# A change to a kernel

A Trainium2 kernel in Tile for eight cores. Each change is traced through the code before it is run; then its result is given, and at the end why.

## The inputs

From the reference program:

~~~python
kernel_name = 'mk_prb_d1_jaxref_r4_e89807'
_drawn_inputs = setup_float32
def setup_float32(seed: int=0):
    np.random.seed(seed)
    _w = jnp.asarray
    def _L0_attn_setup():
        import jax, jax.numpy as jnp
        import numpy as np
        B, T, D, H, R = (1, 1024, 256, 16, 64)
        HD = D // H
        STD = 0.02
        def _low_rank_proj(x, a, b):
            mid = jnp.einsum('btd,hdr->bhtr', x, a)
            return jnp.einsum('bhtr,hrd->bhtd', mid, b)
        key = jax.random.key(0)
        ks = jax.random.split(key, 8)
        return {'hidden_states': jax.random.normal(ks[0], (B, T, D), jnp.float32), 'q_a': STD * jax.random.normal(ks[1], (H, D, R), jnp.float32), 'q_b': STD * jax.random.normal(ks[2], (H, R, HD), jnp.float32), 'k_a': STD * jax.random.normal(ks[3], (H, D, R), jnp.float32), 'k_b': STD * jax.random.normal(ks[4], (H, R, HD), jnp.float32), 'v_w': STD * jax.random.normal(ks[5], (D, D), jnp.float32), 'v_b': jnp.zeros((D,), jnp.float32), 'o_w': STD * jax.random.normal(ks[6], (D, D), jnp.float32), 'o_b': jnp.zeros((D,), jnp.float32)}
    _L0_attn_in = _L0_attn_setup()
    def _L0_ffn_setup():
        import jax, jax.numpy as jnp
        import numpy as np
        N_EXPERT_CAPACITY = 2
        key = jax.random.key(0)
        k1, k2, k3, k4 = jax.random.split(key, 4)
        B, S, D, E, F = (8, 256, 256, 8, 512)
        x = jax.random.normal(k1, (B, S, D), dtype=jnp.float32)
        choice_w = jax.random.uniform(k2, (E, D), dtype=jnp.float32, minval=-1.0, maxval=1.0) * (1.0 / np.sqrt(D))
        w1 = jax.random.uniform(k3, (E, D, F), dtype=jnp.float32, minval=-1.0, maxval=1.0) * (1.0 / np.sqrt(D))
        w2 = jax.random.uniform(k4, (E, F, D), dtype=jnp.float32, minval=-1.0, maxval=1.0) * (1.0 / np.sqrt(F))
        return {'x': x, 'choice_w': choice_w, 'w1': w1, 'w2': w2}
    _L0_ffn_in = _L0_ffn_setup()
    _d = {'L0_attn_hidden_states': _L0_attn_in['hidden_states'], 'L0_attn_q_a': _L0_attn_in['q_a'], 'L0_attn_q_b': _L0_attn_in['q_b'], 'L0_attn_k_a': _L0_attn_in['k_a'], 'L0_attn_k_b': _L0_attn_in['k_b'], 'L0_attn_v_w': _L0_attn_in['v_w'], 'L0_attn_v_b': _L0_attn_in['v_b'], 'L0_attn_o_w': _L0_attn_in['o_w'], 'L0_attn_o_b': _L0_attn_in['o_b'], 'L0_ffn_choice_w': _L0_ffn_in['choice_w'], 'L0_ffn_w1': _L0_ffn_in['w1'], 'L0_ffn_w2': _L0_ffn_in['w2']}
    _x0 = _d['L0_attn_hidden_states']
    _d['L0_attn_hidden_states'] = jax.random.normal(jax.random.fold_in(jax.random.key(0), 1), (16, 512, 256), dtype=_x0.dtype)
    del _x0
    return _d
def setup_float32(seed=0):
    import zlib
    import numpy as np
    out = dict(_drawn_inputs(seed))
    spreads = {'L0_attn_v_b': (0.0, 0.292), 'L0_attn_o_b': (0.0, 0.1)}
    factors = {'L0_attn_q_a': 8.0,
     'L0_attn_q_b': 8.0,
     'L0_attn_k_a': 8.0,
     'L0_attn_k_b': 8.0,
     'L0_attn_v_w': 4.8}
    for name, (base, spread) in spreads.items():
        noise = np.random.default_rng([zlib.crc32(name.encode()), seed]).standard_normal(out[name].shape)
        drawn = base * np.exp(spread * noise) if base else spread * noise
        out[name] = jnp.asarray(drawn.astype(out[name].dtype))
    for name, factor in factors.items():
        out[name] = (out[name] * factor).astype(out[name].dtype)
    return out
def setup_inputs():
    return {k: jnp.asarray(v).astype(jnp.bfloat16) for k, v in setup_float32(0).items()}
~~~

## The kernel

This version passes the check below. Parts that the changes do not touch are left out, as marked.

~~~python
import concourse.bass as bass
import concourse.tile as tile
from concourse import mybir
from concourse.masks import make_identity
F32 = mybir.dt.float32
BF = mybir.dt.bfloat16
I32 = mybir.dt.int32
ACT = mybir.ActivationFunctionType
ALU = mybir.AluOpType
AX = mybir.AxisListType
CORES = ("core_a", "core_b", "hbm")
SHIFT = 26.0
def input_shard_spec():
    return {"L0_attn_hidden_states": (CORES, None, None)}
def kernel(tc, ins, outs):
    nc = tc.nc
    V, A, G, PE, SY = nc.vector, nc.scalar, nc.gpsimd, nc.tensor, nc.sync
    x = ins["L0_attn_hidden_states"]
    out = outs[0]
    NB = 2
    with (
        tc.sbuf_pool(name="cst", bufs=1) as cst,
        tc.sbuf_pool(name="wrk", bufs=2) as wrk,
        tc.sbuf_pool(name="ptp", bufs=20) as ptp,
        tc.psum_pool(name="psc", bufs=2) as psc,
        tc.psum_pool(name="psm", bufs=2) as psm,
        tc.psum_pool(name="psy", bufs=1) as psy,
        tc.tile_pool(name="drm", bufs=1, space=bass.MemoryType.DRAM) as drm,
    ):
        def sb(shape, dt, name):
            return cst.tile(shape, dt, name=name)
        early_cm = tc.sbuf_pool(name="early", bufs=1)
        early = early_cm.__enter__()
        def eb(shape, dt, name):
            return early.tile(shape, dt, name=name)
        def mps(shape, dt, name="mps"):
            return psm.tile(shape, dt, name=name, tag="mps")
        x_sb = sb([128, 8, 256], BF, "x_sb")
        qa = eb([128, 32, 64], BF, "qa")
        ka = eb([128, 32, 64], BF, "ka")
        qb = eb([128, 16, 16], BF, "qb")
        kb = eb([128, 16, 16], BF, "kb")
        vw = eb([128, 2, 256], BF, "vw")
        ow = sb([128, 2, 256], BF, "ow")
        cw = eb([8, 256], BF, "cw")
        vb = sb([128, 2], BF, "vb")
        ob = sb([128, 256], BF, "ob")
        w1 = sb([128, 8, 2, 512], BF, "w1")
        w2 = sb([128, 8, 4, 256], BF, "w2")
        xv = x[:, :, :].rearrange("b (t p) d -> p (b t) d", p=128)
        kav = ins["L0_attn_k_a"][:, :, :].flatten().rearrange("(p j r) -> p j r", p=128, j=32)
        qav = ins["L0_attn_q_a"][:, :, :].flatten().rearrange("(p j r) -> p j r", p=128, j=32)
        SY.dma_start(out=x_sb[:, 0:4], in_=xv[:, 0:4])
        SY.dma_start(out=ka[0:64], in_=kav[0:64])
        SY.dma_start(out=qa[0:64], in_=qav[0:64])
        SY.dma_start(out=x_sb[:, 4:8], in_=xv[:, 4:8])
        for (t_, n_) in ((kb, "L0_attn_k_b"), (qb, "L0_attn_q_b")):
            src = ins[n_][:, :, :].rearrange("h r e -> r h e")
            for hh in range(2):
                SY.dma_start(out=t_[64 * hh : 64 * hh + 64], in_=src)
        SY.dma_start(out=cw[:], in_=ins["L0_ffn_choice_w"][:, :])
        SY.dma_start(out=ka[64:128], in_=kav[64:128])
        SY.dma_start(out=qa[64:128], in_=qav[64:128])
        SY.dma_start(out=vw[:], in_=ins["L0_attn_v_w"][:, :].rearrange("(a p) i -> p a i", p=128))
        SY.dma_start(out=ow[:], in_=ins["L0_attn_o_w"][:, :].rearrange("(a p) i -> p a i", p=128))
        with nc.allow_non_contiguous_dma(reason="512-byte bias vector"):
            SY.dma_start(out=vb[:], in_=ins["L0_attn_v_b"][:].rearrange("(a p) -> p a", p=128))
        SY.dma_start(out=ob[:], in_=ins["L0_attn_o_b"][:].partition_broadcast(128))
        for e in range(8):
            SY.dma_start(out=w1[:, e], in_=ins["L0_ffn_w1"][e].rearrange("(p h) f -> p h f", h=2))
        SY.dma_start(out=w2[:, 0:4], in_=ins["L0_ffn_w2"][0:4].rearrange("e (a p) d -> p e a d", p=128))
        SY.dma_start(out=w2[:, 4:8], in_=ins["L0_ffn_w2"][4:8].rearrange("e (a p) d -> p e a d", p=128))
        ident = sb([128, 128], BF, "ident")
        make_identity(nc, ident[:])
        ip_i = sb([128, 1], I32, "ip_i")
        G.iota(ip_i[:], pattern=[[0, 1]], base=0, channel_multiplier=1)
        tmp_i = sb([128, 1], I32, "tmp_i")
        maskO = sb([128, 1], F32, "maskO")
        maskE = sb([128, 1], F32, "maskE")
        shb = sb([128, 1], F32, "shb")
        G.memset(shb[:], -SHIFT)
        warm = sb([128, 1], F32, "warm")
        A.activation(warm[:], shb[:], ACT.Exp)
        vpad = sb([128, NB * 4, 16, 32], BF, "vpad")
        V.memset(vpad[:], 0.0)
        identf = sb([128, 128], F32, "identf")
        make_identity(nc, identf[:])
        ones = sb([128, 128], BF, "ones")
        G.memset(ones[:], 1.0)
        onespad = sb([128, 4, 32], BF, "onespad")
        G.memset(onespad[:], 0.0)
        for i in range(4):
            G.memset(onespad[:, i, 8 * i : 8 * i + 8], 1.0)
        iota_p = sb([128, 1], F32, "iota_p")
        row_i = eb([128, 128], I32, "row_i")
        G.iota(row_i[:], pattern=[[1, 128]], base=1, channel_multiplier=0)
        iota_row = sb([128, 128], BF, "iota_row")
        tmp_i2 = sb([128, 1], I32, "tmp_i2")
        c1 = sb([128, 1], F32, "c1")
        bd_i = eb([128, 128], I32, "bd_i")
        G.iota(bd_i[:], pattern=[[1, 128]], base=128, channel_multiplier=-1)
        bd_i2 = eb([128, 128], I32, "bd_i2")
        bd = sb([128, 128], BF, "bd")
        st = sb([128, 8, 6], F32, "st")
        mv = sb([128, 8, 2], F32, "mv")
        rstd = sb([128, 8], F32, "rstd")
        xn = sb([128, 8, 256], BF, "xn")
# ... lines 108 to 110 left out
        def stats(i):
            V.bn_stats(st[:, i], x_sb[:, i])
            V.bn_aggr(mv[:, i], st[:, i])
        def newton(b):
            bs = slice(4 * b, 4 * b + 4)
            V.tensor_scalar(va[:, bs], mv[:, bs, 1], 1e-5, None, ALU.add)
            yield
            V.tensor_scalar(si[:, bs], va[:, bs].bitcast(I32), 1, None, ALU.logical_shift_right)
            yield
            V.tensor_scalar(rstd[:, bs].bitcast(I32), si[:, bs], -1.0, float(0x5F3759DF), ALU.mult, ALU.add)
            yield
            for _ in range(3):
                V.tensor_tensor(sq[:, bs], rstd[:, bs], rstd[:, bs], ALU.mult)
                yield
                V.scalar_tensor_tensor(sq[:, bs], sq[:, bs], -0.5, va[:, bs], ALU.mult, ALU.mult)
                yield
                V.scalar_tensor_tensor(rstd[:, bs], sq[:, bs], 1.5, rstd[:, bs], ALU.add, ALU.mult)
                yield
        def dsl(ap2, H):
            return ap2.rearrange("p (m h) -> p h m", h=2)[:, H]
        xT = eb([128, 2, 1024], BF, "xT")
        xnT = sb([128, 2, 1024], BF, "xnT")
        def xpose(src, dst, b, e0, e1):
            tp = mps([128, 2, 512], BF)
            for i in range(4):
                for H in range(2):
                    PE.transpose(tp[:, H, 128 * i : 128 * i + 128], dsl(src[:, b * 4 + i], H), ident[:])
            sl = slice(512 * b, 512 * b + 512)
            if e0 is e1 is A:
                A.copy(dst[:, :, sl], tp[:])
            else:
                for H, e in enumerate((e0, e1)):
                    if e is A:
                        A.copy(dst[:, H, sl], tp[:, H])
                    else:
                        V.tensor_copy(dst[:, H, sl], tp[:, H])
        WT = {}
        aTs = {}
        def w_xpose(nm, g):
            a_ = ka if nm == "k" else qa
            ps = slice(64 * g, 64 * g + 64)
            tp = psc.tile([128, 16, 64], BF, name="tp", tag="sc")
            aT = eb([128, 64, 16], BF, f"aT{nm}{g}")
            for jh in range(2):
                for jj in range(8 * jh, 8 * jh + 8):
                    PE.transpose(tp[:, jj], a_[ps, 2 * jj : 2 * jj + 2, :].rearrange("p a r -> p (a r)"), ident[ps, ps])
                A.copy(aT[:, :, 8 * jh : 8 * jh + 8], tp[:, 8 * jh : 8 * jh + 8].rearrange("p j d -> p d j"))
            aTs[nm, g] = aT
        def w_fold(nm, g, tags, eng):
            b_ = kb if nm == "k" else qb
            aT = aTs[nm, g]
            for H in range(2):
                wp = psy.tile([128, 128], F32, name="wp", tag=tags[H]) if tags else mps([128, 128], F32)
                for h in range(8):
                    PE.matmul(
                        wp[:, 16 * h : 16 * h + 16],
                        lhsT=aT[64 * H : 64 * H + 64, 8 * h : 8 * h + 8, :].rearrange("r d j -> r (d j)"),
                        rhs=b_[64 * H : 64 * H + 64, 8 * g + h, :],
                        start=True, stop=True,
                    )
                w_ = sb([128, 128], BF, f"W{nm}{g}{H}")
                if eng is A:
                    A.copy(w_[:], wp[:])
                else:
                    V.tensor_copy(w_[:], wp[:])
                WT[nm, g, H] = w_
        qT = sb([128, 2, 1024], BF, "qT")
        kE = sb([128, 2, 1024], BF, "kE")
        kO = sb([128, 2, 1024], BF, "kO")
        def proj_qk(b, g, qeng=None):
            for nm in ("k", "q"):
                pp = mps([128, 512], F32)
                for H in range(2):
                    PE.matmul(pp[:], lhsT=WT[nm, g, H][:], rhs=xnT[:, H, 512 * b : 512 * b + 512], start=(H == 0), stop=(H == 1))
                sl = slice(512 * b, 512 * b + 512)
                if nm == "q":
                    if qeng is A:
                        A.copy(qT[:, g, sl], pp[:])
                    else:
                        V.tensor_copy(qT[:, g, sl], pp[:])
                else:
                    kt = wrk.tile([128, 512], BF, name="kt")
                    A.copy(kt[:], pp[:])
                    V.tensor_scalar(kE[:, g, sl], kt[:], maskE[:], None, ALU.mult)
                    V.tensor_scalar(kO[:, g, sl], kt[:], maskO[:], None, ALU.mult)
        vT = sb([128, 2, 256], BF, "vT")
        def proj_v(b):
            for s2 in range(2):
                pp = mps([128, 2, 256], F32)
                for s in range(2):
                    t = b * 4 + s2 * 2 + s
                    for H in range(2):
                        PE.matmul(pp[:, s], lhsT=xnT[:, H, 128 * t : 128 * t + 128], rhs=vT[:, H], start=(H == 0), stop=(H == 1))
                t0 = b * 4 + s2 * 2
                src = pp[:].rearrange("p s (hp par e) -> p (s hp) par e", par=2, e=16)
# ... lines 206 to 213 stand in the diff
            for i in range(4):
                stats(i)
            xpose(x_sb, xT, 0, A, A)
            w_xpose("k", 0)
            n0 = newton(0)
            for _ in range(3):
                next(n0)
            V.tensor_scalar(tmp_i[:], ip_i[:], 16, None, ALU.bitwise_and)
            next(n0)
            V.tensor_scalar(maskO[:], tmp_i[:], 16.0, None, ALU.is_equal)
            next(n0)
            V.tensor_scalar(maskE[:], tmp_i[:], 0.0, None, ALU.is_equal)
            next(n0)
            V.tensor_scalar(tmp_i2[:], ip_i[:], 4, None, ALU.logical_shift_right)
            next(n0)
            V.tensor_scalar(c1[:], tmp_i2[:], 1.0, None, ALU.add)
            next(n0)
            V.tensor_scalar(bd_i2[:], bd_i[:], 15, None, ALU.bitwise_and)
            next(n0)
            V.tensor_scalar(bd[:], bd_i2[:], 0.0, None, ALU.is_equal)
            for _ in n0:
                pass
            w_xpose("q", 0)
            w_fold("k", 0, "YL", A)
            for i in range(4):
                V.tensor_scalar(xn[:, i], x_sb[:, i], mv[:, i, 0:1], rstd[:, i : i + 1], ALU.subtract, ALU.mult)
            xpose(x_sb, xT, 1, A, A)
            w_fold("q", 0, "YL", A)
            stats(4)
            stats(5)
            xpose(xn, xnT, 0, A, V)
            stats(6)
            stats(7)
            tpc = lps([128, 2, 8], BF)
            for H in range(2):
                PE.transpose(tpc[:, H], dsl(cw[:], H), ident[0:8, 0:8])
            V.tensor_copy(cwT[:], tpc[:])
            proj_qk(0, 0, A)
            rp = lps([128, 9, 8], F32)
            for H in range(2):
                PE.matmul(rp[:, 8], lhsT=ones[:], rhs=cwT[:, H], start=(H == 0), stop=(H == 1))
            for i in range(8):
                for H in range(2):
                    PE.matmul(rp[:, i], lhsT=xT[:, H, 128 * i : 128 * i + 128], rhs=cwT[:, H], start=(H == 0), stop=(H == 1))
            for _ in newton(1):
                pass
        yu = sb([128, 2, NB, 512], BF, "yu")
# ... lines 261 to 307 stand in the diff
                            h = g * 8 + 2 * r + par
                            first = j == 0 and par == 0 and (not isL or g == 0)
                            last = j == 3 and par == 1 and (not isL or g == 1)
                            PE.matmul(
                                dst[32 * r : 32 * r + 32, 128 * j : 512],
                                lhsT=onespad[:, 2 * g + par] if isL else vpad[:, b * 4 + j, h],
# ... lines 314 to 324 stand in the diff
            rl = wrk.tile([128, 4, 16], F32, name="rl")
            V.reciprocal(rl[:], ltp[:].rearrange("p t (c k) -> p t c k", k=8)[:, :, :, 0])
# ... lines 327 to 431 stand in the diff
                    oh[:, t],
                    iota_row[:, None, :].to_broadcast([128, 8, 128]),
# ... lines 434 to 501 stand in the diff
        y = lb([128, 8, 2, 256], BF, "y")
        outv = out[:, :, :].rearrange("(r b) (t p) d -> b t p r d", b=2, p=128)
        with tc.collective(replica_groups=[list(range(8))], shared_outs=[w1[:], qT[:], kE[:], kO[:], xnT[:]], sems=8) as cc:
            for b in range(NB):
                for eh in range(2):
                    yp = psc.tile([128, 4, 256], F32, name="yp", tag="sc")
                    for e4 in range(4):
                        e = eh * 4 + e4
                        for f in range(4):
                            PE.matmul(yp[:, e4], lhsT=hTs[e][:, f, 128 * b : 128 * b + 128], rhs=w2[:, e, f], start=(f == 0), stop=(f == 3))
                    for e4 in range(4):
                        e = eh * 4 + e4
                        g_ = gsb[:, b * 8 + e : b * 8 + e + 1]
                        A.activation(y[:, e, b], yp[:, e4], ACT.Copy, scale=g_)
                for t in range(4):
                    i = b * 4 + t
                    op = mps([128, 256], F32)
                    PE.matmul(op[:], lhsT=ident[:], rhs=x_sb[:, i], start=True, stop=False)
                    for g in range(2):
                        PE.matmul(op[:], lhsT=yT[:, g, b, 128 * t : 128 * t + 128], rhs=owT[:, g], start=False, stop=False)
                    for e in range(8):
                        PE.matmul(op[:], lhsT=ohT[:, b * 8 + e, 128 * t : 128 * t + 128], rhs=y[:, e, b], start=False, stop=(e == 7))
                    V.tensor_tensor(mine[i][:], op[:], bias[:], ALU.add)
                    inc = cc.remote_dma_broadcast_einops(every[i], mine[i][:], remote_sem=cc.sems[i], repeat="R p f -> S p R f")
                    cc.wait_inc(cc.sems[i], inc, acquire=[every[i]])
                    SY.dma_start(out=outv[b, t], in_=every[i])
        late_cm.__exit__(None, None, None)
~~~

## The check

Each version is built for the chip and then run in the instruction-level simulator with its race detector on. The run must end, and the outputs must be finite and agree with the reference within bounds. A version can fail by a data race, a semaphore race, a deadlock, NaN or inf, wrong values, a read of memory that it has not written, or a refusal by the build. The simulator fills memory that was never written with NaN and refuses most reads of bytes that still belong to an earlier tile. Tile gives a tile its slot at its first write; tiles of one tag take their slots in the order in which the code first writes them, while other ready work may be reordered; a deadlock over slots is found when the kernel is built.

## Change 1, to the kernel above

~~~diff
--- before.py
+++ after.py
@@ -206,8 +206,7 @@
                 dst = vpad[:, t0 : t0 + 2].rearrange("p s (hp par) w -> p (s hp) (par w)", par=2)
                 for par in range(2):
                     V.tensor_copy(dst[:, :, par * 48 : par * 48 + 16], src[:, :, par])
-        def lps(shape, dt):
-            return psy.tile(shape, dt, name="lps", tag="L")
+        lps = mps
         cwT = sb([128, 2, 8], BF, "cwT")
         sew = sb([128, 8], F32, "sew")
         with tc.manual_schedule(engines={mybir.EngineType.PE, mybir.EngineType.Activation, mybir.EngineType.DVE}):
@@ -261,47 +260,56 @@
         yT = sb([128, 2, NB, 512], BF, "yT")
         pts = {}
         Ls = {}
-        def quad(b, g, qd):
+        us = {}
+        late_cm = tc.sbuf_pool(name="late", bufs=1, reuse_waits="tile")
+        def lb(shape, dt, name):
+            return late.tile(shape, dt, name=name)
+        units = [(b, g, qd, kind) for b in range(NB) for g in range(2) for qd in range(2) for kind in range(5)]
+        def score(i):
+            b, g, qd, kind = units[i]
             rr = (2 * qd, 2 * qd + 1)
-            for kind in range(5):
-                u = psc.tile([128, 2, 512], F32, name="u", tag="sc")
-                pt = ptp.tile([128, 2, 512], BF, name="pt")
-                if kind < 2:
-                    items = [(0, kind, 0)]
-                elif kind < 4:
-                    items = [(0, kind - 2, 1), (384, kind - 2, 3)]
-                else:
-                    items = [(0, 0, 2), (256, 1, 2)]
-                for c0, par, j in items:
-                    kk = kE if par == 0 else kO
-                    n = 512 - 128 * j
-                    for bank in range(2):
-                        r = rr[bank]
-                        PE.matmul(
-                            u[:, bank, c0 : c0 + n],
-                            lhsT=kk[32 * r : 32 * r + 32, g, 512 * b + 128 * j : 512 * b + 128 * j + 128],
-                            rhs=qT[32 * r : 32 * r + 32, g, 512 * b + 128 * j : 512 * b + 512],
-                            start=True, stop=True, skip_group_check=True,
-                        )
-                        pts[b, g, r, par, j] = (pt, bank, c0)
-                A.activation(pt[:], u[:], ACT.Exp, bias=shb[:], scale=0.25)
-                if kind < 2:
-                    aps = [(pt[:, :, 0:128], [[0, 2], [1, 128]])]
-                elif kind < 4:
-                    aps = [(pt[:, :, 0:128], [[0, 2], [1, 128]]), (pt[:, :, 384:512], [[0, 2], [1, 128]])]
-                else:
-                    blk = pt[:].rearrange("p a (c t) -> p a c t", c=2)[:, :, :, 0:128]
-                    aps = [(blk, [[0, 2], [0, 2], [1, 128]])]
-                for blk, pat in aps:
-                    G.affine_select(out=blk, in_=blk, pattern=pat, compare_op=ALU.is_ge, fill=0.0, base=0, channel_multiplier=-1)
+            u = psc.tile([128, 2, 512], F32, name="u", tag="sc")
+            pt = ptp.tile([128, 2, 512], BF, name="pt")
+            us[i] = u, pt
+            if kind < 2:
+                items = [(0, kind, 0)]
+            elif kind < 4:
+                items = [(0, kind - 2, 1), (384, kind - 2, 3)]
+            else:
+                items = [(0, 0, 2), (256, 1, 2)]
+            for c0, par, j in items:
+                kk = kE if par == 0 else kO
+                n = 512 - 128 * j
+                for bank in range(2):
+                    r = rr[bank]
+                    PE.matmul(
+                        u[:, bank, c0 : c0 + n],
+                        lhsT=kk[32 * r : 32 * r + 32, g, 512 * b + 128 * j : 512 * b + 128 * j + 128],
+                        rhs=qT[32 * r : 32 * r + 32, g, 512 * b + 128 * j : 512 * b + 512],
+                        start=True, stop=True, skip_group_check=True,
+                    )
+                    pts[b, g, r, par, j] = (pt, bank, c0)
+        def expo(i):
+            u, pt = us.pop(i)
+            kind = units[i][3]
+            A.activation(pt[:], u[:], ACT.Exp, bias=shb[:], scale=0.25)
+            if kind < 2:
+                aps = [(pt[:, :, 0:128], [[0, 2], [1, 128]])]
+            elif kind < 4:
+                aps = [(pt[:, :, 0:128], [[0, 2], [1, 128]]), (pt[:, :, 384:512], [[0, 2], [1, 128]])]
+            else:
+                blk = pt[:].rearrange("p a (c t) -> p a c t", c=2)[:, :, :, 0:128]
+                aps = [(blk, [[0, 2], [0, 2], [1, 128]])]
+            for blk, pat in aps:
+                G.affine_select(out=blk, in_=blk, pattern=pat, compare_op=ALU.is_ge, fill=0.0, base=0, channel_multiplier=-1)
         def av(b, g):
             if g == 0:
                 Ls[b] = psy.tile([128, 512], F32, name="L", tag="L")
             L = Ls[b]
             Y = psy.tile([128, 512], F32, name="Y", tag="Y")
-            for dst, isL in ((Y, 0), (L, 1)):
-                for j in range(4):
-                    for par in range(2):
+            for j in range(4):
+                for par in range(2):
+                    for dst, isL in ((Y, 0), (L, 1)):
                         for r in range(4):
                             pt, bank, c0 = pts[b, g, r, par, j]
                             n = 512 - 128 * j
@@ -314,11 +322,15 @@
                                 rhs=pt[:, bank, c0 : c0 + n],
                                 start=first, stop=last, skip_group_check=True,
                             )
+                    if (j, par) != (3, 1):
+                        yield
             V.tensor_copy(yu[:, g, b], Y[:])
+            yield
         def norm(b):
             L = Ls[b]
             Lsb = wrk.tile([128, 512], F32, name="Lsb")
             A.copy(Lsb[:], L[:])
+            yield
             ltp = mps([128, 4, 128], F32)
             for t in range(4):
                 PE.transpose(ltp[:, t], Lsb[:, 128 * t : 128 * t + 128], identf[:])
@@ -327,105 +339,145 @@
             rlb = wrk.tile([128, 4, 2, 4, 2, 16], BF, name="rlb")
             for t in range(4):
                 for g in range(2):
-                    G.tensor_copy(
+                    V.tensor_copy(
                         rlb[:, t, g],
                         rl[:, t].rearrange("p (r g c) -> p g r c", r=4, g=2)[:, g][:, :, :, None].to_broadcast([128, 4, 2, 16]),
                     )
+            yield
+            yield
             for g in range(2):
                 R = mps([128, 512], F32)
                 for t in range(4):
                     PE.matmul(R[:, 128 * t : 128 * t + 128], lhsT=rlb[:, t, g].rearrange("p r c e -> p (r c e)"), rhs=ident[:], start=True, stop=True)
                 V.tensor_tensor(yT[:, g, b], yu[:, g, b], R[:], ALU.mult)
-        tpv = mps([128, 4, 128], BF)
-        for H in range(2):
-            for a in range(2):
-                PE.transpose(tpv[:, H * 2 + a], dsl(vw[:, a], H), ident[:])
-        V.tensor_copy(vT[:].rearrange("p h (a o) -> p (h a) o", a=2), tpv[:])
-        quad(0, 0, 0)
-        V.tensor_copy(sew[:], rp[:, 8])
+                yield
+        def g_vT():
+            tpv = mps([128, 4, 128], BF)
+            for H in range(2):
+                for a in range(2):
+                    PE.transpose(tpv[:, H * 2 + a], dsl(vw[:, a], H), ident[:])
+            yield
+            V.tensor_copy(vT[:].rearrange("p h (a o) -> p (h a) o", a=2), tpv[:])
+        def g_w(nm):
+            a_, b_ = (ka, kb) if nm == "k" else (qa, qb)
+            ps = slice(64, 128)
+            tp = mps([128, 16, 64], BF)
+            aT = eb([128, 64, 16], BF, f"aT{nm}1")
+            for jh in range(2):
+                for jj in range(8 * jh, 8 * jh + 8):
+                    PE.transpose(tp[:, jj], a_[ps, 2 * jj : 2 * jj + 2, :].rearrange("p a r -> p (a r)"), ident[ps, ps])
+                yield
+                A.copy(aT[:, :, 8 * jh : 8 * jh + 8], tp[:, 8 * jh : 8 * jh + 8].rearrange("p j d -> p d j"))
+            yield
+            aTs[nm, 1] = aT
+            w_fold(nm, 1, None, V)
+            yield
+        def g_proj_v(b):
+            for s2 in range(2):
+                pp = mps([128, 2, 256], F32)
+                for s in range(2):
+                    t = b * 4 + s2 * 2 + s
+                    for H in range(2):
+                        PE.matmul(pp[:, s], lhsT=xnT[:, H, 128 * t : 128 * t + 128], rhs=vT[:, H], start=(H == 0), stop=(H == 1))
+                t0 = b * 4 + s2 * 2
+                src = pp[:].rearrange("p s (hp par e) -> p (s hp) par e", par=2, e=16)
+                dst = vpad[:, t0 : t0 + 2].rearrange("p s (hp par) w -> p (s hp) (par w)", par=2)
+                for par in range(2):
+                    V.tensor_copy(dst[:, :, par * 48 : par * 48 + 16], src[:, :, par])
+                yield
+        def g_proj_qk(b, g):
+            sl = slice(512 * b, 512 * b + 512)
+            for nm in ("k", "q"):
+                pp = mps([128, 512], F32)
+                for H in range(2):
+                    PE.matmul(pp[:], lhsT=WT[nm, g, H][:], rhs=xnT[:, H, sl], start=(H == 0), stop=(H == 1))
+                yield
+                if nm == "q":
+                    V.tensor_copy(qT[:, g, sl], pp[:])
+                else:
+                    kt = wrk.tile([128, 512], BF, name="kt")
+                    A.copy(kt[:], pp[:])
+                    V.tensor_scalar(kE[:, g, sl], kt[:], maskE[:], None, ALU.mult)
+                    V.tensor_scalar(kO[:, g, sl], kt[:], maskO[:], None, ALU.mult)
+        def g_xnT1():
+            tp = mps([128, 2, 512], BF)
+            for i in range(4):
+                for H in range(2):
+                    PE.transpose(tp[:, H, 128 * i : 128 * i + 128], dsl(xn[:, 4 + i], H), ident[:])
+            yield
+            A.copy(xnT[:, 0, 512:1024], tp[:, 0])
+            V.tensor_copy(xnT[:, 1, 512:1024], tp[:, 1])
         lg = eb([128, 8, 8], F32, "lg")
         t1 = eb([128, 8, 8], F32, "t1")
         m8 = sb([128, 8], F32, "m8")
-        V.tensor_tensor(t1[:], mv[:, :, 0:1].to_broadcast([128, 8, 8]), sew[:, None, :].to_broadcast([128, 8, 8]), ALU.mult)
-        V.tensor_tensor(lg[:], rp[:, 0:8], t1[:], ALU.subtract)
-        V.tensor_tensor(lg[:], lg[:], rstd[:, :, None].to_broadcast([128, 8, 8]), ALU.mult)
-        V.tensor_reduce(m8[:], lg[:], AX.X, ALU.max)
-        V.tensor_tensor(lg[:], lg[:], m8[:, :, None].to_broadcast([128, 8, 8]), ALU.subtract)
-        A.activation(lg[:], lg[:], ACT.Exp)
         s8 = sb([128, 8], F32, "s8")
-        V.tensor_reduce(s8[:], lg[:], AX.X, ALU.add)
-        V.reciprocal(s8[:], s8[:])
         prob = eb([128, 8, 8], F32, "prob")
-        V.tensor_tensor(prob[:], lg[:], s8[:, :, None].to_broadcast([128, 8, 8]), ALU.mult)
         probh = sb([128, 8, 8], BF, "probh")
-        V.tensor_scalar(probh[:], prob[:], 0.5, None, ALU.mult)
         prep = eb([128, 4, 8, 2, 8], F32, "prep")
-        pv = prob[:].rearrange("p (b t) e -> p t b e", b=2)
-        for t in range(4):
-            V.tensor_copy(prep[:, t], pv[:, t][:, None].to_broadcast([128, 8, 2, 8]))
-        vps = lps([128, 512], F32)
-        for t in range(4):
-            PE.transpose(vps[:, 128 * t : 128 * t + 128], prep[:, t].rearrange("p r b e -> p (r b e)"), identf[:])
         VV = eb([128, 512], F32, "VV")
-        V.tensor_copy(VV[:], vps[:])
         lo = sb([128, 1], F32, "lo")
         thr = sb([128, 1], F32, "thr")
+        base = sb([128, 1], F32, "base")
         cnt = sb([128, 1], F32, "cnt")
         ind = sb([128, 1], BF, "ind")
         junk = eb([128, 512], BF, "junk")
-        w = 1.0 / 9.0
-        V.memset(lo[:], 0.0)
-        V.tensor_scalar(thr[:], c1[:], w, lo[:], ALU.mult, ALU.add)
-        NIT = 8
-        base = sb([128, 1], F32, "base")
-        for it in range(NIT):
-            V.tensor_scalar(junk[:], VV[:], thr[:], None, ALU.is_ge, ALU.add, accum_out=cnt[:])
-            V.tensor_scalar(ind[:], cnt[:], 127.5, None, ALU.is_ge)
-            npz = lps([128, 1], F32)
-            PE.matmul(npz[:], lhsT=bd[:], rhs=ind[:], start=True, stop=True)
-            if it < NIT - 1:
-                V.tensor_scalar(base[:], c1[:], w / 9.0, lo[:], ALU.mult, ALU.add)
-                V.scalar_tensor_tensor(thr[:], npz[:], w, base[:], ALU.mult, ALU.add)
-            V.scalar_tensor_tensor(lo[:], npz[:], w, lo[:], ALU.mult, ALU.add)
-            w = w / 9.0
         msk = eb([128, 512], F32, "msk")
-        V.tensor_scalar(msk[:], VV[:], lo[:], None, ALU.is_ge)
         cum = eb([128, 512], F32, "cum")
         zer = eb([128, 512], BF, "zer")
-        G.memset(zer[:], 0.0)
-        V.tensor_tensor_scan(cum[:], msk[:], zer[:], 0.0, ALU.add, ALU.add)
         pos = eb([128, 512], BF, "pos")
-        V.tensor_tensor(pos[:], cum[:], msk[:], ALU.mult)
+        posT = sb([128, 4, 16], BF, "posT")
         posd = drm.tile([16, 512], BF, name="posd")
-        SY.dma_start(out=posd[:], in_=pos[0:16])
-        ptps = lps([128, 4, 128], BF)
-        for t in range(4):
-            PE.transpose(ptps[:, t], pos[:, 128 * t : 128 * t + 128], ident[:])
-        posT = sb([128, 4, 16], BF, "posT")
-        V.tensor_copy(posT[:], ptps[:, :, 0:16])
-        V.tensor_scalar(iota_p[:], ip_i[:], 1.0, None, ALU.add)
-        V.tensor_copy(iota_row[:], row_i[:])
-        proj_v(0)
-        w_xpose("k", 1)
-        w_fold("k", 1, None, V)
-        w_xpose("q", 1)
-        w_fold("q", 1, None, V)
-        proj_qk(0, 1)
-        quad(0, 0, 1)
-        for i in range(4, 8):
-            G.tensor_scalar(xn[:, i], x_sb[:, i], mv[:, i, 0:1], rstd[:, i : i + 1], ALU.subtract, ALU.mult)
-        xpose(xn, xnT, 1, A, V)
-        quad(0, 1, 0)
-        av(0, 0)
-        proj_qk(1, 0)
-        early_cm.__exit__(None, None, None)
-        late_cm = tc.sbuf_pool(name="late", bufs=1, reuse_waits="tile")
-        late = late_cm.__enter__()
-        def lb(shape, dt, name):
-            return late.tile(shape, dt, name=name)
-        xin = lb([128, 2, 8, 2, 128], BF, "xin")
+        def g_router():
+            V.tensor_copy(sew[:], rp[:, 8])
+            V.tensor_tensor(t1[:], mv[:, :, 0:1].to_broadcast([128, 8, 8]), sew[:, None, :].to_broadcast([128, 8, 8]), ALU.mult)
+            V.tensor_tensor(lg[:], rp[:, 0:8], t1[:], ALU.subtract)
+            V.tensor_tensor(lg[:], lg[:], rstd[:, :, None].to_broadcast([128, 8, 8]), ALU.mult)
+            V.tensor_reduce(m8[:], lg[:], AX.X, ALU.max)
+            V.tensor_tensor(lg[:], lg[:], m8[:, :, None].to_broadcast([128, 8, 8]), ALU.subtract)
+            yield
+            A.activation(lg[:], lg[:], ACT.Exp)
+            V.tensor_reduce(s8[:], lg[:], AX.X, ALU.add)
+            V.reciprocal(s8[:], s8[:])
+            V.tensor_tensor(prob[:], lg[:], s8[:, :, None].to_broadcast([128, 8, 8]), ALU.mult)
+            pv = prob[:].rearrange("p (b t) e -> p t b e", b=2)
+            for t in range(4):
+                V.tensor_copy(prep[:, t], pv[:, t][:, None].to_broadcast([128, 8, 2, 8]))
+            V.tensor_scalar(probh[:], prob[:], 0.5, None, ALU.mult)
+            yield
+            yield
+            vps = mps([128, 512], F32)
+            for t in range(4):
+                PE.transpose(vps[:, 128 * t : 128 * t + 128], prep[:, t].rearrange("p r b e -> p (r b e)"), identf[:])
+            V.tensor_copy(VV[:], vps[:])
+            w = 1.0 / 9.0
+            V.memset(lo[:], 0.0)
+            V.tensor_scalar(thr[:], c1[:], w, lo[:], ALU.mult, ALU.add)
+            NIT = 8
+            for it in range(NIT):
+                V.tensor_scalar(junk[:], VV[:], thr[:], None, ALU.is_ge, ALU.add, accum_out=cnt[:])
+                V.tensor_scalar(ind[:], cnt[:], 127.5, None, ALU.is_ge)
+                yield
+                npz = mps([128, 1], F32)
+                PE.matmul(npz[:], lhsT=bd[:], rhs=ind[:], start=True, stop=True)
+                if it < NIT - 1:
+                    V.tensor_scalar(base[:], c1[:], w / 9.0, lo[:], ALU.mult, ALU.add)
+                    V.scalar_tensor_tensor(thr[:], npz[:], w, base[:], ALU.mult, ALU.add)
+                V.scalar_tensor_tensor(lo[:], npz[:], w, lo[:], ALU.mult, ALU.add)
+                w = w / 9.0
+            V.tensor_scalar(msk[:], VV[:], lo[:], None, ALU.is_ge)
+            V.tensor_tensor_scan(cum[:], msk[:], zer[:], 0.0, ALU.add, ALU.add)
+            V.tensor_tensor(pos[:], cum[:], msk[:], ALU.mult)
+            SY.dma_start(out=posd[:], in_=pos[0:16])
+            yield
+            ptps = mps([128, 4, 128], BF)
+            for t in range(4):
+                PE.transpose(ptps[:, t], pos[:, 128 * t : 128 * t + 128], ident[:])
+            V.tensor_copy(posT[:], ptps[:, :, 0:16])
+            yield
         gsb = sb([128, 16], F32, "gsb")
-        def dispatch(b):
+        hTs = {}
+        ohT = sb([128, 16, 512], BF, "ohT")
+        def g_dispatch(b):
             oh = wrk.tile([128, 4, 8, 128], BF, name="oh", bufs=1)
             for t in range(4):
                 V.tensor_tensor(
@@ -434,68 +486,101 @@
                     posT[:, t, b * 8 : b * 8 + 8, None].to_broadcast([128, 8, 128]),
                     ALU.is_equal,
                 )
-            for H in range(2):
-                for eq in range(2):
-                    pp = mps([128, 4, 128], F32)
-                    for t in range(4):
-                        PE.matmul(pp[:], lhsT=dsl(xn[:, b * 4 + t], H), rhs=oh[:, t, 4 * eq : 4 * eq + 4], start=(t == 0), stop=(t == 3))
-                    V.tensor_copy(xin[:, H, 4 * eq : 4 * eq + 4, b], pp[:])
+            for eq in range(2):
+                pps = [mps([128, 4, 128], F32) for _ in range(2)]
+                for t in range(4):
+                    for H in range(2):
+                        PE.matmul(pps[H][:], lhsT=dsl(xn[:, b * 4 + t], H), rhs=oh[:, t, 4 * eq : 4 * eq + 4], start=(t == 0), stop=(t == 3))
+                    if t < 3:
+                        yield
+                for H in range(2):
+                    V.tensor_copy(xin[:, H, 4 * eq : 4 * eq + 4, b], pps[H][:])
+                yield
             gp = mps([128, 8], F32)
             for e in range(8):
                 for t in range(4):
                     PE.matmul(gp[:, e : e + 1], lhsT=oh[:, t, e], rhs=probh[:, b * 4 + t, e : e + 1], start=(t == 0), stop=(t == 3))
             V.tensor_copy(gsb[:, b * 8 : b * 8 + 8], gp[:])
-        quad(0, 1, 1)
-        proj_v(1)
-        dispatch(0)
-        hTs = {}
-        def ffn_h(e):
-            hp = psc.tile([128, 4, 256], F32, name="hp", tag="sc")
-            for f in range(4):
-                for H in range(2):
-                    PE.matmul(hp[:, f], lhsT=w1[:, e, H, 128 * f : 128 * f + 128], rhs=xin[:, H, e], start=(H == 0), stop=(H == 1))
-            th = late.tile([128, 4, 256], BF, name="th", bufs=2)
-            A.activation(th[:], hp[:], ACT.Tanh, scale=0.5)
+            yield
+        def g_h(e, ps=None):
             hT = late.tile([128, 4, 256], BF, name=f"hT{e}")
-            V.scalar_tensor_tensor(hT[:], th[:], 1.0, hp[:], ALU.add, ALU.mult)
+            for f2 in range(2):
+                hp = mps([128, 2, 256], F32)
+                for f in range(2):
+                    for H in range(2):
+                        PE.matmul(hp[:, f], lhsT=w1[:, e, H, 256 * f2 + 128 * f : 256 * f2 + 128 * f + 128], rhs=xin[:, H, e], start=(H == 0), stop=(H == 1))
+                yield
+                th = late.tile([128, 2, 256], BF, name="th", bufs=3)
+                A.activation(th[:], hp[:], ACT.Tanh, scale=0.5)
+                V.scalar_tensor_tensor(hT[:, 2 * f2 : 2 * f2 + 2], th[:], 1.0, hp[:], ALU.add, ALU.mult)
             hTs[e] = hT
-        quad(1, 0, 0)
-        av(0, 1)
-        norm(0)
-        dispatch(1)
-        proj_qk(1, 1)
-        quad(1, 0, 1)
-        ffn_h(0)
-        ffn_h(1)
-        ffn_h(2)
-        quad(1, 1, 0)
-        av(1, 0)
-        ffn_h(3)
-        ffn_h(4)
-        quad(1, 1, 1)
-        for e in range(5, 8):
-            ffn_h(e)
-        av(1, 1)
-        norm(1)
-        ohT = sb([128, 16, 512], BF, "ohT")
-        for c in range(4):
+        owT = sb([128, 2, 256], BF, "owT")
+        bias = sb([128, 256], F32, "bias")
+        def g_bias():
+            tpo = mps([128, 4, 128], BF)
+            for gi in range(2):
+                for a in range(2):
+                    PE.transpose(tpo[:, gi * 2 + a], ow[:, a, 128 * gi : 128 * gi + 128], ident[:])
+            V.tensor_copy(owT[:].rearrange("p g (a o) -> p (g a) o", a=2), tpo[:])
+            vbb = wrk.tile([128, 2, 128], BF, name="vbb", bufs=1)
+            V.tensor_copy(vbb[:], vb[:, :, None].to_broadcast([128, 2, 128]))
+            yield
+            bps = mps([128, 256], F32)
+            for gi in range(2):
+                PE.matmul(bps[:], lhsT=vbb[:, gi], rhs=owT[:, gi], start=(gi == 0), stop=(gi == 1))
+            V.tensor_tensor(bias[:], bps[:], ob[:], ALU.add)
+            yield
+        def g_ohT(c):
             posbc = wrk.tile([128, 4, 512], BF, name="posbc")
             SY.dma_start(out=posbc[:], in_=posd[4 * c : 4 * c + 4, :].flatten().partition_broadcast(128).rearrange("p (a t) -> p a t", a=4))
             for i in range(4):
                 V.tensor_scalar(ohT[:, 4 * c + i], posbc[:, i], iota_p[:], None, ALU.is_equal)
-        owT = sb([128, 2, 256], BF, "owT")
-        tpo = mps([128, 4, 128], BF)
-        for gi in range(2):
-            for a in range(2):
-                PE.transpose(tpo[:, gi * 2 + a], ow[:, a, 128 * gi : 128 * gi + 128], ident[:])
-        V.tensor_copy(owT[:].rearrange("p g (a o) -> p (g a) o", a=2), tpo[:])
-        vbb = lb([128, 2, 128], BF, "vbb")
-        V.tensor_copy(vbb[:], vb[:, :, None].to_broadcast([128, 2, 128]))
-        bps = mps([128, 256], F32)
-        for gi in range(2):
-            PE.matmul(bps[:], lhsT=vbb[:, gi], rhs=owT[:, gi], start=(gi == 0), stop=(gi == 1))
-        bias = lb([128, 256], F32, "bias")
-        V.tensor_tensor(bias[:], bps[:], ob[:], ALU.add)
+        G.memset(zer[:], 0.0)
+        V.tensor_scalar(iota_p[:], ip_i[:], 1.0, None, ALU.add)
+        V.tensor_copy(iota_row[:], row_i[:])
+        for i in range(4, 8):
+            G.tensor_scalar(xn[:, i], x_sb[:, i], mv[:, i, 0:1], rstd[:, i : i + 1], ALU.subtract, ALU.mult)
+        queue = [
+            (0, g_vT()), (0, g_w("k")), (0, g_w("q")), (0, g_proj_v(0)), (5, g_proj_qk(0, 1)),
+            (9, g_xnT1()), (10, g_proj_qk(1, 0)), (10, g_proj_v(1)), (11, av(0, 0)),
+            (21, av(0, 1)), (22, g_proj_qk(1, 1)), (22, g_dispatch(0)), (23, g_dispatch(1)), (24, norm(0)),
+            (31, av(1, 0)), (32, g_h(0)), (32, g_h(1)), (32, g_h(2)), (32, g_h(3)), (32, g_h(4)),
+        ]
+        ROUTER_AT = [0, 1, 2, 3, 5, 6, 8, 9, 11, 12, 14, 15, 19, 20]
+        router = g_router()
+        active = []
+        with tc.manual_schedule(engines={mybir.EngineType.PE, mybir.EngineType.Activation}):
+            score(0)
+            for i in range(40):
+                if i + 1 < 40:
+                    score(i + 1)
+                expo(i)
+                for _ in range(ROUTER_AT.count(i)):
+                    next(router, None)
+                if i == 21:
+                    for _ in router:
+                        pass
+                    early_cm.__exit__(None, None, None)
+                    late = late_cm.__enter__()
+                    xin = lb([128, 2, 8, 2, 128], BF, "xin")
+                while queue and queue[0][0] <= i:
+                    active.append(queue.pop(0)[1])
+                n = 0
+                while active and n < 2:
+                    for gen in active[:2]:
+                        n += 1
+                        if next(gen, "end") == "end":
+                            active.remove(gen)
+                            n -= 1
+            for _, gen in queue:
+                active.append(gen)
+            tail = [av(1, 1)] + active + [norm(1), g_h(5), g_h(6), g_h(7), g_bias()]
+            while tail:
+                for gen in tail[:2]:
+                    if next(gen, "end") == "end":
+                        tail.remove(gen)
+            for c in range(4):
+                g_ohT(c)
         every = [w1[:, 2 * i : 2 * i + 2].rearrange("p e h f -> p (e h f)").rearrange("p (r d) -> p r d", r=8) for i in range(4)]
         every += [t_[:].rearrange("p g t -> p (g t)").rearrange("p (r d) -> p r d", r=8) for t_ in (qT, kE, kO, xnT)]
         mine = [lb([128, 256], BF, f"mine{i}") for i in range(8)]
~~~

### Trace

1. Hunks in order.
 - `lps = mps`: the router tiles leave psy tag "L" for psm tag "mps" (2 slots).
 - `quad` splits into `score(i)` (psc "sc") and `expo(i)` (ptp, 20 slots). `late_cm` is created earlier and entered at `i == 21`.
 - `av` becomes a generator that interleaves Y and L. `norm` becomes a generator, and its `rlb` copies move from G to V.
 - Projections, weight folds, router, dispatch, FFN and bias become generators. `th` is halved with bufs=3; `vbb` moves to wrk and `bias` to cst.
 - The straight sequence becomes a `queue` run two generators at a time under `tc.manual_schedule(engines={PE, Activation})`.

2. PSUM banks. psc takes 2 tiles of 4096 B, 4 banks. psm takes 2 banks and psy (Y, L) takes 2. The total is 8, which the Trainium skill gives as the whole of PSUM. The new tiles `mps([128, 4, 128], F32)`, `mps([128, 2, 256], F32)` and `mps([128, 16, 64], BF)` are each 2048 B. They fit.

3. SBUF. cst gains `bias` (1024 B) and wrk gains `vbb` (512 B). late loses both (1536 B), and `th` goes from 2 x 2048 to 3 x 1024. The net is 1024 B less, so there is no space growth.

4. Does `rp` on "mps" block the two slots? In the prologue `tpc` is consumed by `V.tensor_copy(cwT[:], tpc[:])`, and the two `pp` tiles of `proj_qk(0, 0, A)` are consumed in place. `rp` then holds one slot. At i=0, `ROUTER_AT.count(0)` is 1, so the first router step runs before any queue generator and makes both reads of `rp`. That closes it.

5. First trips.
 - i=0: `g_vT` writes `tpv` and `g_w("k")` writes `tp`. Two slots are held.
 - i=1: `g_vT` copies and ends. `g_w("k")` does its second half and, on the extra pass, its last `A.copy`; `g_w("q")` then takes a slot.
 - i=2: `w_fold("k", 1, None, V)` uses two `wp` tiles one after the other beside q's `tp`. Slots come from a free pool, so the slot of the first `wp` serves the second.
 - i=3: the router's `vps` takes the free slot and is copied in the same step. `g_w("q")` then folds, and `g_proj_v(0)` consumes its `pp` in the step.
 No more than two are needed at once.

6. Trips 5 to 20. `g_proj_qk` holds one `pp` over a yield. Beside it the router's `npz` is written and consumed within a step. `g_xnT1` runs alone at i=9. At i=12 `g_proj_qk(1, 0)` and `g_proj_v(1)` end, and `av(0, 0)` starts with two steps per trip. It has 7 yields in the loop and one after the copy, so it ends at i=16. pt of unit 20 reuses unit 0's slot at `expo(20)`, after those readers in code order. This is in order.

7. Router and early pool. Step 12 (i=15) issues the `posd` store, step 13 (i=19) writes `posT`, step 14 (i=20) ends. At i=21 the early pool closes after its last users, and `xin` is made before any dispatch. `proj_qk(1, 1)` ends at i=24, before `score(30)` at i=29 reads its bytes.

8. Accumulation. With Y and L interleaved, each `start` falls on the first matmul of its own bank and 32-row quadrant (`dst[32 * r : 32 * r + 32, 128 * j : 512]`, j=0 covering all columns). The Trainium skill says `first_mm` clears only the bank and quadrants written, so neither bank disturbs the other.

9. The V copies of `rlb` read and write SBUF only, which VectorE may do. The lines of `av` between hunks hold only part of its loop's body, which the change leaves as it was.

10. Middle trips with dispatch. Each `g_dispatch` takes `oh` from `wrk.tile(..., name="oh", bufs=1)` and then two "mps" tiles at once, `pps = [mps(...) for _ in range(2)]`. Both are held over three yields. Can two dispatches be active together?
 - i=21: `av(0, 1)` steps 1 and 2.
 - i=22: av step 3; `g_proj_qk(1, 1)` step 1.
 - i=23: av step 4; proj step 2.
 - i=24: av step 5, proj ends, so n is 1 and the `while` runs again: av step 6; dispatch(0) step 1 (`oh` written, both `pps` written at t=0).
 - i=25: av step 7; d0 step 2.
 - i=26: av step 8 (last matmuls, copy to `yu`); d0 step 3.
 - i=27: av ends and n returns to 0. d0 step 4 does t=3 and the two copies, n=1. The `while` runs again with `active[:2]` = [d0, d1]. d0 step 5 writes a new pair of `pps` (eq=1, t=0), so n=2. The `for` still has d1, and d1 step 1 is traced too.

11. What d1 step 1 needs. Its `V.tensor_tensor(` into `oh` is the first write of a second "oh" tile while bufs=1. The first "oh" is still to be read by d0's matmuls for eq=1, t=1 to 3, and by the `gp` loop (`lhsT=oh[:, t, e]`). Those are all traced after d1's step. d1's matmuls at t=0 also first-write two "mps" tiles, while d0 holds both slots until its copies after t=3.

12. Can a reordering escape it? PE is named in `tc.manual_schedule`, so d1's t=0 matmuls stand ahead of d0's t=1 matmuls in PE's order. They wait for `oh` of d1, which waits for `oh` of d0 to be released, which waits for PE instructions behind them. That is a cycle. Freedom of order on PE would not help either: `gp` of d0 is an "mps" tile written after d1's `pps` in code, so it cannot take a slot before them. They need d1's `oh`, which needs `gp`'s matmuls to have finished reading d0's `oh`. The cycle stands on tag order alone.

13. Remaining places. The tail pairs `av(1, 1)`, whose tiles are in psy, with whatever is left; `g_h` holds one `hp` per yield and `norm` holds tiles only within a step. The `every`/`mine` part is unchanged. Whether `late_cm` may be created before early closes depends on the builder; it is only entered afterwards.

14. Weighing. No earlier point in the order gives a race, a NaN or a refusal. The cycle of steps 10 to 12 follows from fixed Python order and holds on every schedule. The forecast is that the build stops on a slot deadlock at the two dispatches, over "oh" with its one slot and "mps" with its two.

Verdict before the run: it deadlocks (chance of passing: 4 in 100).

### Result

The version deadlocked.

~~~text
concourse.bass_interp.DeadlockException: Deadlock detected!
Tile oh_1071 (needed by I-1072, InstTensorTensor from kernel.py::483) is waiting for a slot of tag 'oh' (without tag= or offset=, a tile's tag is its name) of pool 'wrk' (bufs=1); all of that tag's slots are held by oh_1010.
If the tiles on a line above must be live at the same time, raise bufs= for their tag or give some of them another tag.
Core 0, ins I-1078, InstMatmult from kernel.py::493 deadlocked waiting for instruction I-1072, InstTensorTensor from kernel.py::483 to complete in instruction I-1078
Core 0, ins I-1079, InstMatmult from kernel.py::493 deadlocked waiting for instruction I-1072, InstTensorTensor from kernel.py::483 to complete in instruction I-1079
Core 0, ins I-1079, InstMatmult from kernel.py::493 deadlocked waiting for instruction I-1078, InstMatmult from kernel.py::493 to start in instruction I-1079
Core 0, ins I-1082, InstMatmult from kernel.py::285 deadlocked waiting for instruction I-1079, InstMatmult from kernel.py::493 to start in instruction I-1082
Core 0, ins I-1083, InstMatmult from kernel.py::285 deadlocked waiting for instruction I-1082, InstMatmult from kernel.py::285 to start in instruction I-1083
Core 0, ins I-1084, InstMatmult from kernel.py::285 deadlocked waiting for instruction I-1083, InstMatmult from kernel.py::285 to start in instruction I-1084
Core 0, ins I-1085, InstMatmult from kernel.py::285 deadlocked waiting for instruction I-1082, InstMatmult from 
~~~

## Trying a fix

Steps 10 to 12 found this fault. `I-1072` is the second dispatch's write of `oh_1071`; `oh_1010`, the first dispatch's tile, holds the only slot of `oh`. `I-1078` and `I-1079` are second-dispatch matmuls waiting for `I-1072`, and the `I-1082` chain queues behind them. The message is cut.

~~~diff
--- before.py
+++ after.py
@@ -488,13 +488,12 @@
                 )
             for eq in range(2):
-                pps = [mps([128, 4, 128], F32) for _ in range(2)]
-                for t in range(4):
-                    for H in range(2):
-                        PE.matmul(pps[H][:], lhsT=dsl(xn[:, b * 4 + t], H), rhs=oh[:, t, 4 * eq : 4 * eq + 4], start=(t == 0), stop=(t == 3))
-                    if t < 3:
-                        yield
                 for H in range(2):
-                    V.tensor_copy(xin[:, H, 4 * eq : 4 * eq + 4, b], pps[H][:])
-                yield
+                    pp = mps([128, 4, 128], F32)
+                    for t in range(4):
+                        PE.matmul(pp[:], lhsT=dsl(xn[:, b * 4 + t], H), rhs=oh[:, t, 4 * eq : 4 * eq + 4], start=(t == 0), stop=(t == 3))
+                        if t == 1:
+                            yield
+                    V.tensor_copy(xin[:, H, 4 * eq : 4 * eq + 4, b], pp[:])
+                    yield
             gp = mps([128, 8], F32)
             for e in range(8):
@@ -544,5 +543,5 @@
             (0, g_vT()), (0, g_w("k")), (0, g_w("q")), (0, g_proj_v(0)), (5, g_proj_qk(0, 1)),
             (9, g_xnT1()), (10, g_proj_qk(1, 0)), (10, g_proj_v(1)), (11, av(0, 0)),
-            (21, av(0, 1)), (22, g_proj_qk(1, 1)), (22, g_dispatch(0)), (23, g_dispatch(1)), (24, norm(0)),
+            (21, av(0, 1)), (22, g_proj_qk(1, 1)), (22, (s for b in range(NB) for s in g_dispatch(b))), (24, norm(0)),
             (31, av(1, 0)), (32, g_h(0)), (32, g_h(1)), (32, g_h(2)), (32, g_h(3)), (32, g_h(4)),
         ]
~~~

One chained generator ends `gp` of the first dispatch before the second writes `oh`. Each dispatch holds one `mps` slot over a yield, so `norm(0)` can take the other. The chain makes 18 yields and ends in the tail's first pass, before `g_h(0)` reads `xin`; `av(1, 0)` has copied its Y by i=39, and `norm(1)` follows `av(1, 1)`. No space is added. The remaining risk is a fault outside this region that the deadlock hid. Chance of passing: 83 in 100.

The patched version passed the check.

The run confirms that the patch cures the fault for the check; it was not run on a chip. Neither hunk was tested alone. The patch gives up the overlap of the two dispatches and the alternation of both `H` halves within one `t` loop. By count, every `g_h` step now falls in the tail, outside the score loop. `norm(1)` still follows `av(1, 1)` only by the count of `g_h` steps, with no guard.

## Why change 1 failed

The message shows a wait for the one slot of `oh`: a tag with `bufs=1` serves a second tile only after every reader of the first. `tc.manual_schedule` fixes PE order, so those readers must also be traced before the second dispatch's matmuls, which wait for the write of its `oh`. Before the change each `dispatch(b)` call ran whole, `gp` included, before the next. The single `pp` follows from the code and was not tested alone: a kept `pps` pair would hold both "mps" slots against `ltp` of `norm(0)`.

On a chip. The build stops while the instructions are being ordered, so no program exists and nothing reaches a chip.

The trace in hindsight. The forecast was right. Steps 10 to 12 decided it, and their count of the trips holds.

Step 3 is false in "so there is no space growth". While `early` is open, `cst` and `wrk` carry 1024 + 512 = 1536 B more, and the late pool's saving does not offset that. The patched version keeps those sizes and builds.

Step 13's doubt about creating `late_cm` before `early` closes is settled for the build, since the patched version keeps that order. Its "`norm` holds tiles only within a step" is true of the PSUM tiles `ltp` and `R`, but `Lsb` and `rlb` are held across yields, harmlessly, since `wrk` has two slots for each and there are two `norm` calls. Step 11's second conflict, two "mps" tiles per dispatch, is absent from the patched version.

To carry over. When straight calls become generators interleaved under a fixed PE order, run the scheduling loop by hand. For each tag, look for a generator that first-writes a tile while another still has untraced readers of the slot it needs. It deadlocks if an instruction that waits for that write stands ahead of one of those readers in the fixed order.
